# A change to a kernel

A Trainium2 kernel in raw Bass for eight cores. Each change is traced through the code before it is run; then its result is given, and at the end why.

## The inputs

From the reference program:

~~~python
kernel_name = 'mk_recurrent_d2_jaxref_1024_00ef1f'
~~~

The reference program's inputs, by name, type and shape, before any split over the cores:

~~~text
L0_attn_x: float32 [8, 2048, 1024]
L0_attn_W_in: float32 [1024, 2080]
L0_attn_w_conv: float32 [4, 1, 2080]
L0_attn_b_conv: float32 [2080]
L0_attn_theta: float32 [1, 1, 32, 32, 4]
L0_attn_decay_slopes: float32 [28]
L0_attn_anchor_slopes: float32 [4]
L0_attn_score_scale: float32 [32]
L0_attn_deriv_logits: float32 [3]
L0_attn_norm_scale: float32 [256]
L0_attn_W_re: float32 [128, 32]
L0_attn_W_im: float32 [128, 32]
L0_attn_W_out: float32 [1024, 1024]
L0_ffn_weight: float32 [1024, 1024]
L0_ffn_bias: float32 [1024]
L0_ffn_delta_w: float32 [1024, 32]
L0_ffn_delta_act: float32 [1]
L1_attn_Wqkv: float32 [3072, 1024]
L1_attn_bqkv: float32 [3072]
L1_attn_Wqa: float32 [1024, 1024]
L1_attn_bqa: float32 [1024]
L1_attn_Wka: float32 [1024, 1024]
L1_attn_bka: float32 [1024]
L1_attn_Wd: float32 [1024, 1024]
L1_attn_bd: float32 [1024]
L1_ffn_gate_w: float32 [8, 1024]
L1_ffn_wg: float32 [8, 1024, 256]
L1_ffn_wu: float32 [8, 1024, 256]
L1_ffn_wd: float32 [8, 256, 1024]
~~~

## The kernel

This version passes the check below. Parts that the changes do not touch are left out, as marked.

~~~python
import numpy as np
import ml_dtypes
import concourse.bass as bass
import concourse.mybir as mybir
from concourse.bass_utils import run_bass_kernel_spmd
F32 = mybir.dt.float32
BF16 = mybir.dt.bfloat16
U32 = mybir.dt.uint32
U16 = mybir.dt.uint16
AF = mybir.ActivationFunctionType
ALU = mybir.AluOpType
AX = mybir.AxisListType
BF16NP = ml_dtypes.bfloat16
T = 2048
D = 1024
NT = T // 128
ND = D // 128
MAGIC = float(np.float32(1.5 * 2 ** 23))
LN2 = float(np.log(2.0))
TWO_PI = float(2 * np.pi)
XW = ND * T + 128
ENGINES = ("sync", "tensor", "vector", "scalar", "gpsimd")
OWN = {"tensor": "te", "vector": "dve", "scalar": "act", "gpsimd": "gp"}
class KB:
    def __init__(self):
        self.nc = bass.Bass("TRN2", target_bir_lowering=False)
        self.H = {}
        self.q = {e: [] for e in ENGINES}
        self.counts = {}
        self.sb = {}
        self._ctx = []
        self.semnames = []
        self.passed = {e: {} for e in ENGINES}
        self.slots = []
    def din(self, name, shape, dt=F32):
        self.H[name] = self.nc.dram_tensor(name, list(shape), dt,
                                           kind="ExternalInput").ap()
        return self.H[name]
    def dout(self, name, shape, dt=F32):
        self.H[name] = self.nc.dram_tensor(name, list(shape), dt,
                                           kind="ExternalOutput").ap()
        return self.H[name]
    def dtmp(self, name, shape, dt=F32):
        self.H[name] = self.nc.dram_tensor(name, list(shape), dt,
                                           kind="Internal").ap()
        return self.H[name]
    def S(self, name, shape, dtype):
        cm = self.nc.sbuf_tensor(name, list(shape), dtype)
        h = cm.__enter__()
        self._ctx.append(cm)
        self.sb[name] = h
        return h
    def PSUM(self, name, shape=(128, 512), dtype=F32):
        cm = self.nc.psum_tensor(name, list(shape), dtype)
        h = cm.__enter__()
        self._ctx.append(cm)
        return h
    def sem(self, *names):
        self.semnames.extend(names)
    def marker(self):
        return len(self._ctx)
    def free_to(self, mark):
        while len(self._ctx) > mark:
            cm = self._ctx.pop()
            cm.__exit__(None, None, None)
    def do(self, eng, f):
        return (OWN[eng], self.op(eng, f, OWN[eng]))
    def need(self, eng, *toks):
        for t in toks:
            if t is not None and self.passed[eng].get(t[0], 0) < t[1]:
                self.passed[eng][t[0]] = t[1]
                self.wait(eng, t[0], t[1])
    def dma(self, eng, slot, f):
        if slot not in self.slots:
            self.slots.append(slot)
            self.sem(slot)
        if self.cnt(slot):
            self.need(eng, (slot, self.cnt(slot)))
        self.counts[slot] = self.cnt(slot) + 16
        self.q[eng].append(
            lambda E, _f=f, _s=slot: _f(E[eng]).then_inc(E["S"][_s], 16))
        return (slot, self.counts[slot])
    def barrier(self, name="ph", but=()):
        but = [t[0] for t in but]
        for s in ["te", "act", "dve", "gp"] + self.slots:
            if self.cnt(s) and s not in but:
                self.need("sync", (s, self.cnt(s)))
        v = self.op("sync", lambda e: e.nop(), name)
        for eng in ("tensor", "vector", "scalar", "gpsimd"):
            self.wait(eng, name, v)
        return v
    def op(self, eng, f, inc=None, n=1):
        if inc is None:
            self.q[eng].append(lambda E, _f=f: _f(E[eng]))
            return None
        self.counts[inc] = self.counts.get(inc, 0) + n
        v = self.counts[inc]
        self.q[eng].append(
            lambda E, _f=f, _s=inc, _n=n: _f(E[eng]).then_inc(E["S"][_s], _n))
        return v
    def cnt(self, sem):
        return self.counts.get(sem, 0)
    def wait(self, eng, sem, val):
        assert val <= self.cnt(sem), (sem, val, self.cnt(sem))
        self.q[eng].append(
            lambda E, _s=sem, _v=val: E[eng].wait_ge(E["S"][_s], _v))
    def finalize(self):
        nc = self.nc
        semctx = []
        S = {}
        for n in self.semnames:
            cm = nc.semaphore(n)
# ... lines 113 to 116 left out
        E = {"S": S}
        def runner(engname):
            def _run(eng):
                E[engname] = eng
                for f in self.q[engname]:
                    f(E)
            return _run
# ... lines 124 to 160 left out
def host_l0_inputs(inputs):
# ... lines 162 to 170 left out
    h["l0_wconv_sr"] = np.ascontiguousarray(np.tile(wc[:, 2048:2080].T, (4, 1)))
    h["l0_bconv_r"] = np.ascontiguousarray(
        inputs["L0_attn_b_conv"][:2048].reshape(16, 128).T)
    h["l0_bconv_sr"] = np.ascontiguousarray(np.tile(
        inputs["L0_attn_b_conv"][2048:2080].reshape(32, 1), (4, 1)))
    h["l0_slopes"] = np.ascontiguousarray(np.tile(np.concatenate(
        [inputs["L0_attn_decay_slopes"], inputs["L0_attn_anchor_slopes"]]
    ).reshape(32, 1), (4, 1)))
    h["l0_score"] = np.ascontiguousarray(np.tile(
# ... lines 180 to 219 left out
    kb = KB()
# ... lines 221 to 235 left out
    kb.PSALL = kb.PSUM("PS", (128, 4096))
# ... lines 237 to 256 left out
    kb.barrier(but=kb.t_pw + kb.t_d2)
# ... lines 258 to 260 left out
    do, need = kb.do, kb.need
# ... lines 262 to 277 left out
def emit_l0_ffn(kb):
    H, sb, do, need, dma = kb.H, kb.sb, kb.do, kb.need, kb.dma
    PS = kb.PSALL
    xn_fm, g0 = sb["xn_fm"], sb["g0"]
    NP = NT // 2
# ... lines 283 to 311 left out
    wv = H["L0_ffn_weight"].rearrange("(k n p) d -> k p n d", p=128, n=2)
    xv = H["x0"].rearrange("(k n p) d -> k p n d", p=128, n=2)
    def load_pair(n, after=None):
        src = wv[n] if n < 4 else xv[n - 4]
        need("sync", after)
        return dma("sync", f"s_xt{n % 3}", lambda e, _n=n, _s=src: e.dma_start(
            out=xt[_n % 3][:].rearrange("p (n d) -> p n d", n=2), in_=_s))
# ... lines 319 to 338 left out
    kb.t_wz = {n: emit_wz_load(kb, n, None) for n in range(3)}
# ... lines 340 to 353 left out
    t_sp = do("scalar", lambda e: e.activation(svec[:, 7:8], svec[:, 7:8], AF.Ln,
                                               bias=1.0, scale=1.0))
    def quant(src, out, n, f_s, wide, after, early=None, late=None):
        amax, scl, rs = qs[:, 0:64], qs[:, 64:128], qs[:, 128:192]
        s3 = src.rearrange("p (b k) -> p b k", k=32)
        a = qa[:, 0:2 * D]
        a3 = a.rearrange("p (b k) -> p b k", k=32)
# ... lines 361 to 424 left out
    def stats(p):
        n, L = p + 4, lst[:, p * 16:(p + 1) * 16]
        need("scalar", t_xt[n], t_init)
        for j in range(2):
            for k, fn in enumerate((AF.Identity, AF.Square)):
                need("scalar", t_junk[0])
                t = t_junk[0] = do("scalar", lambda e, _j=j, _k=k, _f=fn: e.activation(
                    junk[:], xt[n % 3][:, _j * D:(_j + 1) * D], _f, bias=0.0,
                    scale=1.0, accum_out=L[:, 2 * _k + _j:2 * _k + _j + 1]))
        t_raw[p] = t
    def moments(p):
        L = lst[:, p * 16:(p + 1) * 16]
# ... lines 437 to 454 left out
    def shift(p):
        L = lst[:, p * 16:(p + 1) * 16]
        need("vector", t_raw[p])
        t_stat[p] = do("vector", lambda e: e.tensor_tensor(
            L[:, 12:14], L[:, 4:6], L[:, 10:12], ALU.mult))
# ... lines 460 to 473 left out
        kb.t_xt_last = t_f
# ... lines 475 to 483 left out
    def first_norm():
        shift(0)
        normalize(0)
        moments(1)
# ... lines 488 to 630 left out
    WT = 512
# ... lines 632 to 689 left out
    def rows(name, dst, r0, src, after):
        need("sync", after)
        return [dma("sync", f"s_{name}{j}", lambda e, _j=j: e.dma_start(
            out=dst[r0:r0 + 32, _j * WT:(_j + 1) * WT],
            in_=src[_j * 32:(_j + 1) * 32, :])) for j in range(4)]
    kb.t_pw = rows("pw", sb["pw_bf"], 0, pw_r, t_w)
    kb.t_d2 = rows("dh", sb["d2"], 0, dh, t) + rows("dl", sb["d2"], 32, dl, t_d)
def emit_wz_load(kb, n, after):
    it, kind = n // 2, n % 2
    fc = it % 8 + 8 * kind
    kb.need("gpsimd", after)
    return kb.dma("gpsimd", f"s_wz{n % 3}", lambda e: e.dma_start(
        out=kb.sb[f"wz{n % 3}"][:], in_=kb.H["l0_wz"][fc]))
def emit_l0_attn(kb):
    H, sb, do, need, dma = kb.H, kb.sb, kb.do, kb.need, kb.dma
    PS = kb.PSALL
# ... lines 706 to 708 left out
    W = 1024
    two = range(2)
# ... lines 711 to 732 left out
    PY, PM = PS[:, 2048:3072], PS[:, 3072:4096]
    t_wz, t_wout = kb.t_wz, None
    ring = {"n": 0, "free": [None, None]}
    def pair():
        k = ring["n"] % 2
        ring["n"] += 1
        need("tensor", ring["free"][k])
        return k, PS[:, k * 1024:(k + 1) * 1024]
    NI = 16
# ... lines 742 to 831 left out
    def turn_1(s):
        it, m = divmod(s, 4)
        c, b = it % 8, it % 2
        th = thd[:, c * 4 + m:c * 4 + m + 1]
        need("scalar", t_xv[it], t_abs.get(s - 2))
        t_u[s] = do("scalar", lambda e: e.activation(
            frac[s % 2][:], xv[b][:], AF.Identity, bias=sb["magic"][:, 0:1],
            scale=th))
    def turn_2(s):
        need("vector", t_u[s])
        return do("vector", lambda e: e.tensor_scalar(
            out=frac[s % 2][:], in0=frac[s % 2][:], scalar1=MAGIC, scalar2=None,
            op0=ALU.subtract))
    def turn_3(s, t):
        it, m = divmod(s, 4)
        c, b = it % 8, it % 2
        th = thd[:, c * 4 + m:c * 4 + m + 1]
        need("vector", t)
        t_frac[s] = do("vector", lambda e: e.scalar_tensor_tensor(
            out=frac[s % 2][:], in0=xv[b][:], scalar=th, in1=frac[s % 2][:],
            op0=ALU.mult, op1=ALU.subtract))
        if m == 3:
            t_xvfree[b] = t_frac[s]
    def sincos(s):
        k = s % 2
        need("scalar", t_frac[s], t_mul.get(s - 2), t_afrfree[0])
        t_sin[s] = do("scalar", lambda e: e.activation(
            sn[k][:], frac[k][:], AF.Sin, bias=0.0, scale=TWO_PI))
        t_abs[s] = do("scalar", lambda e: e.activation(
            afr[:], frac[k][:], AF.Abs, bias=0.0, scale=1.0))
        need("scalar", t_abs[s])
        t_afrfree[0] = t_cos[s] = do("scalar", lambda e: e.activation(
            cn[k][:], afr[:], AF.Sin, bias=sb["halfpi"][:, 0:1], scale=-TWO_PI))
    def values(s, r):
        it = s // 4
        need("vector", t_cos[s], t_pp[it], t_vrfree[r])
        src = cn if r == 0 else sn
        t_mul[s] = do("vector", lambda e: e.tensor_tensor(
            vr[r][:], pp[it % 2][:], src[s % 2][:], ALU.mult))
        return t_mul[s]
# ... lines 872 to 886 left out
    def squares(s):
        k = s % 2
        need("scalar", t_scan[s], t_pe.get(s - 2))
        for r in two:
            t_sq[s] = do("scalar", lambda e, _r=r: e.activation(
                sq[_r][k][:], cs[_r][k][:], AF.Square, bias=0.0, scale=1.0))
# ... lines 893 to 926 left out
    def scale_of(it):
        need("scalar", t_msq[it], t_grfree[0], t_afrfree[0])
        t = do("scalar", lambda e: e.activation(afr[:], PM, AF.Ln, bias=0.0,
                                                scale=1.0 / 256.0))
        t_mfree[0] = t
        need("scalar", t)
        t_afrfree[0] = t_rn[it] = do("scalar", lambda e: e.activation(
            rn[:], afr[:], AF.Exp, bias=0.0, scale=-0.5))
# ... lines 935 to 950 left out
    def y_of(h, c):
        if h == 0:
            return yh[:, c * W:(c + 1) * W]
        if c < 2:
            return yhx[:, c * W:(c + 1) * W]
        return g0[:, (c - 2) * D:(c - 1) * D]
    def bufs(i):
        k = max(i - 7, 0) % 3
        return (*sums_x[k], k, i - 1 if i <= 7 else i - 3 if k == 0 or i > 9 else None)
    def load_x(i):
        _, x, k, last = bufs(i)
        if k:
            need("sync", t_frac[63], t_u[63], t_abs[63])
        need("sync", t_add.get(last))
        t_x[i] = dma("sync", f"s_xr{k}", lambda e: e.dma_start(out=x[:], in_=xr[i]))
# ... lines 966 to 979 left out
        if last is not None and last in t_store:
# ... lines 981 to 991 left out
    def sums(i):
        g, L = bufs(i)[0], lst1[:, i * 8:(i + 1) * 8]
        need("scalar", t_add[i], t_afrfree[0])
        t = do("scalar", lambda e: e.activation(
            afr[:], g[:], AF.Identity, bias=0.0, scale=1.0, accum_out=L[:, 0:1]))
        need("scalar", t)
        t_afrfree[0] = t_sum[i] = do("scalar", lambda e: e.activation(
            afr[:], g[:], AF.Square, bias=0.0, scale=1.0, accum_out=L[:, 1:2]))
    def moments(i):
        L = lst1[:, i * 8:(i + 1) * 8]
# ... lines 1002 to 1012 left out
    def inv_std(i):
        L = lst1[:, i * 8:(i + 1) * 8]
        need("scalar", t_rs[i])
        t = do("scalar", lambda e: e.activation(
            L[:, 4:5], L[:, 3:4], AF.Ln, bias=sb["epst"][:, 0:1], scale=1.0))
        need("scalar", t)
        t_rs[i] = do("scalar", lambda e: e.activation(
            L[:, 5:6], L[:, 4:5], AF.Exp, bias=0.0, scale=-0.5))
    def normalize(i):
        g, L = bufs(i)[0], lst1[:, i * 8:(i + 1) * 8]
        need("vector", t_rs[i], t_mul1[i], t_add[i])
        t = t_tp1[i] = do("vector", lambda e: e.tensor_scalar(
            out=g0[:, i * D:(i + 1) * D], in0=g[:], scalar1=L[:, 2:3],
            scalar2=L[:, 5:6], op0=ALU.add, op1=ALU.mult))
        need("sync", t, t_zmm[15 if i < 8 else 31])
        src = g0[:, i * D:(i + 1) * D].rearrange("p (c q) -> p c q", q=128)
        dst = bass.AP(xn_fm, i * 128, [[XW, 128], [T, ND], [1, 128]])
        t_tp[i] = dma("sync", f"s_tp{i % 4}", lambda e: e.dma_start_transpose(
            dst, src))
# ... lines 1032 to 1041 left out
    NS = 4 * NI
# ... lines 1043 to 1116 left out
def host_l1_consts():
    c = {}
    P = np.zeros((128, 128), BF16NP)
# ... lines 1120 to 1137 left out
    c["c_wmask"] = np.ascontiguousarray(np.tile(band, (1, 6)))
# ... lines 1139 to 1148 left out
    def chunks(wT, n):
        return np.ascontiguousarray(
            wT.reshape(8, 128, n, 128).transpose(2, 1, 0, 3).reshape(n, 128, 1024))
    def resident(wT):
        return np.ascontiguousarray(
            wT.reshape(8, 128, -1).transpose(1, 0, 2).reshape(128, -1))
# ... lines 1155 to 1175 left out
def emit_l1(kb):
    H, sb, do, need, dma = kb.H, kb.sb, kb.do, kb.need, kb.dma
    RQ = kb.S("RQ", (128, 8 * T), BF16)
    RK = kb.S("RK", (128, 8 * T), BF16)
    RV = kb.S("RV", (128, NT * 16 * 65), BF16)
# ... lines 1181 to 1194 left out
    kb.t_l1c = t_c
# ... lines 1196 to 1199 left out
    kb.t_l1i = do("vector", lambda e: e.memset(sb["ones64b"][:], 1.0))
# ... lines 1201 to 1204 left out
def emit_moe(kb):
    H, sb, do, need, dma = kb.H, kb.sb, kb.do, kb.need, kb.dma
    PS = kb.PSALL
    X, G = sb["xn_fm"], sb["g0"]
    inter = [sb["RQ"], sb["RK"]]
    wd = sb["RV"]
    two = range(2)
# ... lines 1212 to 1229 left out
    def load_wgu(e_, after):
        need("gpsimd", after)
        return dma("gpsimd", f"s_wgu{e_ % 2}", lambda e: e.dma_start(
            out=wgu[e_ % 2][:], in_=H["l1_wgu"][e_]))
    t_wgu = {0: kb.t_wgu0, 1: load_wgu(1, None)}
    t_wd = []
    def load_wd(k, after):
        need("gpsimd", after)
        t_wd.append(dma("gpsimd", f"s_wd{k}", lambda e: e.dma_start(
            out=wd[:, k * 4096:(k + 1) * 4096],
            in_=H["l1_wdn"][:, k * 4096:(k + 1) * 4096])))
# ... lines 1241 to 1243 left out
    LG = PS[:, 3584:3712]
# ... lines 1245 to 1273 left out
    t_m = dma("sync", "s_msk", lambda e: e.dma_start(
        out=bass.AP(H["masks"].tensor, 0, [[128, 128], [1, 128]]), in_=msk[:]))
    need("sync", t_m)
    def load_mask(e_, after):
        need("sync", after)
        return dma("sync", f"s_mb{e_ % 2}", lambda e: e.dma_start(
            out=mb[e_ % 2][:],
            in_=bass.AP(H["masks"].tensor, e_ * T, [[0, 128], [1, T]])))
    t_mb = {e_: load_mask(e_, None) for e_ in two}
    t_relu, t_um, t_int = {}, {-1: v}, {}
    for e_ in range(8):
        w = wgu[e_ % 2]
        need("tensor", t_wgu[e_])
        for tt in range(4):
# ... lines 1288 to 1290 left out
            for f in range(4):
                for dc in range(8):
                    g = (lambda e, _w=w, _f=f, _d=dc, _b=bb, _t=tt: e.matmul(
                        PS[:, _b + _f * 512:_b + (_f + 1) * 512],
                        _w[:, _d * 512 + _f * 128:_d * 512 + (_f + 1) * 128],
                        X[:, _d * T + _t * 512:_d * T + (_t + 1) * 512],
                        start=(_d == 0), stop=(_d == 7)))
                    t = (do("tensor", g) if f in (1, 3) and dc == 7
                         else kb.op("tensor", g))
                if f == 1:
# ... lines 1301 to 1304 left out
            need("vector", t, t_mb[e_], t_int.get(n - 1))
            v = t_um[n] = do("vector", lambda e, _b=bb, _e=e_, _t=tt: e.tensor_tensor(
                um[:].rearrange("p (d q) -> p d q", d=2),
                PS[:, _b + 1024:_b + 2048].rearrange("p (d q) -> p d q", d=2),
                mb[_e % 2][:, _t * 512:(_t + 1) * 512].unsqueeze(1)
                .broadcast_to([128, 2, 512]), ALU.mult))
            need("vector", v, t_relu[n])
            v = do("vector", lambda e, _n=n: e.tensor_tensor(
                um[:], um[:], rl[_n % 2][:], ALU.mult))
            need("vector", v)
            dst = bass.AP(inter[e_ // 4], (e_ % 4) * 2 * T + tt * 512,
                          [[8 * T, 128], [T, 2], [1, 512]])
            t_int[n] = do("vector", lambda e, _n=n, _d=dst: e.tensor_tensor(
                _d, um[:].rearrange("p (d q) -> p d q", d=2),
                rl[_n % 2][:].rearrange("p (d q) -> p d q", d=2), ALU.mult))
        if e_ == 1:
            need("vector", *t_b, kb.t_l1i)
            for k, nm in enumerate(("bvh", "bdh")):
                for r in (0, 32):
                    v = do("vector", lambda e, _k=k, _r=r, _n=nm: e.tensor_copy(
                        sb[_n][_r:_r + 1, :], bf_f[_r:_r + 1, _k * 1024:(_k + 1) * 1024]))
                need("vector", v)
                kb.t_bias1 = do("vector", lambda e, _k=k, _n=nm: e.tensor_tensor(
                    sb[_n][32:33, :], bf_f[32:33, _k * 1024:(_k + 1) * 1024],
                    sb[_n][32:33, :], ALU.subtract))
        if e_ + 2 < 8:
# ... lines 1331 to 1337 left out
    for i in range(NT):
        bb = 1024 * (i % 4)
        need("tensor", t_sil.get(i - 4), t_relu[30 + i % 2], t_um[30 + i % 2])
        for s in two:
            for kc in range(16):
                f = (lambda e, _i=i, _s=s, _k=kc, _b=bb: e.matmul(
                    PS[:, _b + _s * 512:_b + (_s + 1) * 512],
                    inter[_k // 8][:, (_k % 8) * T + _i * 128:
                                   (_k % 8) * T + (_i + 1) * 128],
                    wd[:, _k * 1024 + _s * 512:_k * 1024 + (_s + 1) * 512],
                    start=(_k == 0), stop=(_k == 15)))
                t = do("tensor", f) if (s, kc) == (1, 15) else kb.op("tensor", f)
        need("scalar", t)
        t_sil[i] = do("scalar", lambda e, _i=i, _b=bb: e.activation(
            G[:, _i * D:(_i + 1) * D], PS[:, _b:_b + 1024], AF.Silu,
            bias=0.0, scale=1.0))
    return [t_int[31], t_relu[31], t_um[31], t_gu], t, t_sil
def emit_attn(kb, t_gu, t_down, t_sil):
    H, sb, do, need, dma = kb.H, kb.sb, kb.do, kb.need, kb.dma
    PS = kb.PSALL
    X, G, RQ, RK, RV = sb["xn_fm"], sb["g0"], sb["RQ"], sb["RK"], sb["RV"]
    two = range(2)
    NW = 2
    A3 = kb.S("A3", (128, 3 * 3072), BF16)
    wp = [sb["wgu0"][:, i * 1024:(i + 1) * 1024] for i in range(NW)]
    mark = kb.marker()
    raw = [sb["wgu0"][:, 2048 + i * 1024:3072 + i * 1024] for i in two]
    sqr = [kb.S(f"sqr{i}", (128, 1024), BF16) for i in two]
    mark2 = kb.marker()
    cosf = kb.S("cosf", (128, T), BF16)
    sinf = kb.S("sinf", (128, T), BF16)
    wv = RK[:, 0:8192]
    rt = kb.S("rt", (128, 1024), BF16)
    need("sync", *t_gu)
    need("gpsimd", *t_gu)
    t_cos = [dma("sync", "s_" + n, lambda e, _n=n, _t=t: e.dma_start(
        out=_t[:], in_=H[_n][:, :])) for n, t in (("c_cosf", cosf), ("c_sinf", sinf))]
    def chunk(n):
        return n if n < 16 else 16 + (n - 16) // 2 + 8 * (n % 2 == 0)
    def load_wp(n, after):
        need("gpsimd", after)
        return dma("gpsimd", f"s_wp{n % NW}", lambda e: e.dma_start(
            out=wp[n % NW], in_=H["l1_wproj"][chunk(n)]))
    t_wp = {n: load_wp(n, None) for n in range(NW)}
    need("gpsimd", t_down)
    t_wv = [dma("gpsimd", f"s_wv{s}", lambda e, _s=s: e.dma_start(
        out=wv[:, _s * 4096:(_s + 1) * 4096], in_=H["l1_wv"][_s])) for s in two]
    need("tensor", *kb.t_l1c, kb.t_l1i, *[t_sil[i] for i in range(12, 16)])
    need("scalar", *kb.t_l1c, *t_gu)
    need("vector", t_down)
    st = {"raw": [None, None], "sqr": [None, None], "rt": None,
          "z": [None, None], "sq": [None, None], "rot": None, "nrm": None, "n": 0}
    late = []
    def project(oc, rhs, dst, col, rope):
        for hf in two:
            half(oc, hf, rhs, dst[:, (oc % 8) * T + hf * 1024:
                                  (oc % 8) * T + (hf + 1) * 1024], col, rope)
    def half(oc, hf, rhs, o, col, rope):
        w, p, n = wp[oc % NW], oc % 8, st["n"]
        st["n"] += 1
        b = n % 2
        need("tensor", t_wp[oc], st["z"][b])
        for s in two:
            for dc in range(8):
# ... lines 1402 to 1406 left out
                t = do("tensor", f) if (s, dc) == (1, 7) else kb.op("tensor", f)
        if hf == 1 and oc + NW < 32:
            t_wp[oc + NW] = load_wp(oc + NW, t)
        need("scalar", t, st["raw"][b])
        a = st["z"][b] = do("scalar", lambda e: e.activation(
            raw[b][:] if rope else o, PS[:, b * 1024:(b + 1) * 1024], AF.Identity,
            bias=sb["bproj"][:, oc:oc + 1], scale=1.0))
        def turn():
            v = a
            if rope:
                need("tensor", a, st["rot"])
                for s in two:
                    t = do("tensor", lambda e, _s=s: e.matmul(
                        PS[:, 2048 + _s * 512:2560 + _s * 512], sb["rot"][:],
                        raw[b][:, _s * 512:(_s + 1) * 512], start=True, stop=True))
                need("vector", t, *t_cos, st["rt"])
                v = st["rot"] = do("vector", lambda e: e.tensor_tensor(
                    rt[:], PS[:, 2048:3072], sinf[:, hf * 1024:(hf + 1) * 1024],
                    ALU.mult))
                v1 = do("vector", lambda e: e.tensor_tensor(
                    raw[b][:], raw[b][:], cosf[:, hf * 1024:(hf + 1) * 1024],
                    ALU.mult))
                need("vector", v, v1)
                v = do("vector", lambda e: e.tensor_tensor(o, raw[b][:], rt[:],
                                                           ALU.add))
                st["rt"] = st["raw"][b] = v
            need("scalar", v, st["sqr"][b])
            st["sq"][b] = do("scalar", lambda e: e.activation(
                sqr[b][:], o, AF.Square, bias=0.0, scale=1.0))
        def norm():
            need("tensor", st["sq"][b], st["nrm"])
            for s in two:
                t = do("tensor", lambda e, _s=s: e.matmul(
                    PS[0:16, 3072 + _s * 512:3584 + _s * 512],
                    sb["sel"][:, p * 16:(p + 1) * 16],
                    sqr[b][:, _s * 512:(_s + 1) * 512], start=True, stop=True))
            st["sqr"][b] = t
            need("vector", t)
            st["nrm"] = do("vector", lambda e: e.tensor_reduce(
                sb["mx"][:, col + 2 * p + hf:col + 2 * p + hf + 1],
                PS[0:16, 3072:4096], AX.X, ALU.max))
        if len(late) == 2:
            late.pop(0)[1]()
        if late:
            late[-1][0]()
        late.append((turn, norm))
    def settle_late():
        if len(late) == 2:
            late.pop(0)[1]()
        for f in late.pop(0):
            f()
    def bound(col, out):
        nm = sb["nm"]
        need("vector", st["nrm"])
        do("vector", lambda e: e.tensor_reduce(nm[:, 0:1], sb["mx"][:, col:col + 16],
                                               AX.X, ALU.max))
        v = do("vector", lambda e: e.tensor_reduce(
            nm[:, 1:2], sb["mx"][:, col + 16:col + 32], AX.X, ALU.max))
        need("vector", v)
        v = do("vector", lambda e: e.tensor_tensor(nm[:, 2:3], nm[:, 0:1],
                                                   nm[:, 1:2], ALU.mult))
        need("scalar", v)
        a = do("scalar", lambda e: e.activation(nm[:, 3:4], nm[:, 2:3], AF.Ln,
                                                bias=0.0, scale=1.0))
        need("scalar", a)
        a = do("scalar", lambda e: e.activation(nm[:, 4:5], nm[:, 3:4], AF.Exp,
                                                bias=sb["ln8"][:, 0:1], scale=0.5))
        need("vector", a)
        v = do("vector", lambda e: e.tensor_scalar(
            out=sb["dg16"][:], in0=sb["eye16"][:], scalar1=nm[:, 4:5], scalar2=-1.0,
            op0=ALU.mult, op1=ALU.mult))
        need("tensor", v)
        t = do("tensor", lambda e: e.matmul(PS[:, 3072:3088], sb["ones16"][:],
                                            sb["dg16"][:], start=True, stop=True))
        need("vector", t)
        return do("vector", lambda e: e.tensor_copy(out[:], PS[:, 3072:3088]))
    for oc in range(8):
        project(oc, lambda o: X[:, o:o + 512], RQ, 0, True)
    settle_late()
    t_one = do("vector", lambda e: e.memset(
        bass.AP(RV, 64, [[NT * 1040, 128], [65, NT * 16], [1, 1]]), 1.0))
    t_v = {}
    need("tensor", *t_wv, kb.t_bias1)
    for i in range(NT):
        b = i % 2
        need("tensor", st["z"][b], t_v.get(i - 2))
        for s in two:
            o = PS[:, b * 1024 + s * 512:b * 1024 + (s + 1) * 512]
            kb.op("tensor", lambda e, _o=o, _s=s: e.matmul(
                _o, sb["ones64b"][:], sb["bvh"][:, _s * 512:(_s + 1) * 512],
                start=True, stop=False))
            for dc in range(8):
                f = (lambda e, _o=o, _i=i, _s=s, _d=dc: e.matmul(
                    _o, X[:, _d * T + _i * 128:_d * T + (_i + 1) * 128],
                    wv[:, _s * 4096 + _d * 512:_s * 4096 + (_d + 1) * 512],
                    start=False, stop=(_d == 7)))
                t = do("tensor", f) if (s, dc) == (1, 7) else kb.op("tensor", f)
        eng = "scalar" if i % 2 else "vector"
        need(eng, t, t_one)
        dst = bass.AP(RV, i * 1040, [[NT * 1040, 128], [65, 16], [1, 64]])
        src = PS[:, b * 1024:(b + 1) * 1024].rearrange("p (h d) -> p h d", d=64)
        if eng == "scalar":
            t_v[i] = do(eng, lambda e, _d=dst, _s=src: e.activation(
                _d, _s, AF.Identity, bias=0.0, scale=1.0))
        else:
            t_v[i] = do(eng, lambda e, _d=dst, _s=src: e.tensor_copy(_d, _s))
    need("vector", t_v[15], t_v[14])
    st["z"] = [t_v[14], t_v[15]]
    for oc in range(8, 16):
        project(oc, lambda o: X[:, o:o + 512], RK, 16, True)
    settle_late()
    t_b1 = bound(0, sb["negb1"])
    kb.barrier()
    kb.free_to(mark2)
    wmask = X[:, 15360:15360 + 864]
    pw = [kb.S(f"pw{i}", (128, 6 * 256), BF16) for i in range(3)]
    rw = [kb.S(f"rw{i}", (128, 6), F32) for i in two]
    t_wm = dma("sync", "s_wmask", lambda e: e.dma_start(
        out=wmask, in_=H["c_wmask"][:, :]))
    def a3(p, o):
        return (X, p * 3072 + o, XW) if p < 5 else (A3, (p - 5) * 3072 + o, 9216)
    t_e, t_m, t_pv, t_n = {}, {}, {}, {}
    need("scalar", t_b1)
    need("vector", t_wm)
    groups = [(0, 6), (6, 12), (12, 16)]
    def win_scores(n):
        h, (j0, j1) = n // 3, groups[n % 3]
        p, r, b = h // 2, (h % 2) * 64, n % 2
        need("tensor", t_e.get(n - 2))
        for j in range(j0, j1):
            w = 144 if j < 15 else 128
            o = b * 1024 + ((j - j0) // 3) * 512 + ((j - j0) % 3) * 144
            t = do("tensor", lambda e, _o=o, _w=w, _j=j: e.matmul(
                PS[:, _o:_o + _w],
                RK[r:r + 64, p * T + _j * 128:p * T + (_j + 1) * 128],
                RQ[r:r + 64, p * T + _j * 128:p * T + _j * 128 + _w],
                start=True, stop=True, tile_position=(r, 0)))
        need("scalar", t, t_pv.get(n - 2))
        if j1 == 16:
            t = do("tensor", lambda e, _o=o + 128: e.matmul(
                PS[:, _o:_o + 16], RK[r:r + 64, p * T + 15 * 128:p * T + 16 * 128],
                RQ[r:r + 64, p * T + 15 * 128:p * T + 15 * 128 + 16],
                start=True, stop=True, tile_position=(r, 0)))
            need("scalar", t)
        k = j1 - j0
        for c0, nb, nj in ((0, 2, 3),) if k == 6 else ((0, 1, 3), (3, 1, 1)):
            t_e[n] = do("scalar", lambda e, _c=c0, _b=nb, _j=nj: e.activation(
                bass.AP(pw[n % 3], _c * 256, [[1536, 128], [768, _b], [256, _j], [1, 144]]),
                bass.AP(PS, b * 1024 + (_c // 3) * 512,
                        [[4096, 128], [512, _b], [144, _j], [1, 144]]), AF.Exp,
                bias=sb["negb1"][:, h:h + 1], scale=0.125))
        need("vector", t_e[n])
        p3 = pw[n % 3][:, 0:k * 256].rearrange("p (j c) -> p j c", c=256)[:, :, 0:144]
        t_m[n] = do("vector", lambda e: e.tensor_tensor(
            p3, p3, wmask[:, 0:k * 144].rearrange("p (j c) -> p j c", c=144), ALU.mult))
    def win_values(n):
        h, (j0, j1) = n // 3, groups[n % 3]
        p, r, b = h // 2, h % 2, n % 2
        ob = 2048 + 512 * b
        need("tensor", t_m[n], t_n.get(n - 2))
        for j in range(j0, j1):
            o = ob + (j - j0) * 65
            v = RV[:, j * 1040 + h * 65:j * 1040 + (h + 1) * 65]
            f = (lambda e, _o=o, _j=j, _v=v: e.matmul(
                PS[:, _o:_o + 65], pw[n % 3][:, (_j - j0) * 256:(_j - j0) * 256 + 128],
                _v, start=True, stop=(_j == 0)))
            t = do("tensor", f) if j == 0 else kb.op("tensor", f)
            if j > 0:
                src = (pw[n % 3][:, (j - j0) * 256 - 128:(j - j0) * 256] if j > j0
                       else pw[(n - 1) % 3][:, 5 * 256 + 128:6 * 256])
                v = RV[:, (j - 1) * 1040 + h * 65:(j - 1) * 1040 + (h + 1) * 65]
                t = do("tensor", lambda e, _o=o, _p=src, _v=v: e.matmul(
                    PS[:, _o:_o + 65], _p, _v, start=False, stop=True))
        t_pv[n] = t
        k = j1 - j0
        O3 = PS[:, ob:ob + k * 65].rearrange("p (j d) -> p j d", d=65)
        need("vector", t, t_n.get(n - 2))
        v = do("vector", lambda e: e.reciprocal(
            rw[b][:, 0:k], O3[:, :, 64:65].rearrange("p j d -> p (j d)")))
        need("vector", v)
        ten, o, w = a3(p, j0 * 192 + r * 128)
        dst = bass.AP(ten, o, [[w, 128], [192, k], [1, 64]])
        t_n[n] = do("vector", lambda e: e.tensor_tensor(
            dst, O3[:, :, 0:64], rw[b][:, 0:k].unsqueeze(2).broadcast_to([128, k, 64]),
            ALU.mult))
        if n % 6 == 5:
            ten, o, w = a3(p, 0)
            need("gpsimd", t_n[n], *t_af[-2:])
            for hf in two:
                for r in two:
                    g = do("gpsimd", lambda e, _r=r, _h=hf: e.tensor_copy(
                        bass.AP(sb["wgu0"], 2048 + _h * 1024 + _r * 64,
                                [[4096, 128], [128, 8], [1, 64]]),
                        bass.AP(ten, o + _h * 1536 + _r * 128,
                                [[w, 128], [192, 8], [1, 64]])))
                need("sync", g)
                src = raw[hf].rearrange("p (i q) -> p i q", q=128)
                d = RQ[:, p * T + hf * 1024:p * T + (hf + 1) * 1024].rearrange(
                    "p (i q) -> p i q", q=128)
                t_af.append(dma("sync", f"s_af{p}{hf}", lambda e, _d=d, _s=src:
                                e.dma_start_transpose(_d, _s)))
    t_af = []
    for k in range(3):
        do("vector", lambda e, _k=k: e.memset(pw[_k][:], 0.0))
    for ten, w, k in ((X, XW, 80), (A3, 9216, 48)):
        t_ones = do("vector", lambda e, _t=ten, _w=w, _k=k: e.memset(
            bass.AP(_t, 64, [[_w, 128], [192, _k], [1, 64]]), 1.0))
    need("scalar", t_ones)
    win_scores(0)
    for n in range(48):
        if n + 1 < 48:
            win_scores(n + 1)
        win_values(n)
    kb.free_to(mark)
    NB = 3
    NP = 5
    pt = [kb.S(f"pt{i}", (128, 1024), BF16)[:] for i in two] + raw
    pt.append(X[:, 15360:16384])
    nf = [kb.S(f"nf{i}", (128, 512), F32) for i in two]
    rf = [kb.S(f"rf{i}", (128, 512), F32) for i in two]
# ... lines 1627 to 1631 left out
    half2 = kb.S("half2", (128, 2), F32)
    wdT = RQ[:, 0:8192]
    yio = RQ[:, 8192:16384].bitcast(F32)
    xo = [yio[:, i * 2048:i * 2048 + 1024] for i in two]
    yo = [yio[:, i * 2048 + 1024:i * 2048 + 2048] for i in two]
    QA, KA = RK, RV
    x1v = H["x1"].rearrange("(n p) d -> n p d", p=128)
    outv = H["out"].rearrange("(n p) d -> n p d", p=128)
    old = [t_e[46], t_e[47], t_m[46], t_m[47], t_pv[46], t_pv[47], t_n[46], t_n[47],
           *t_af]
    need("vector", *old)
    need("scalar", *old)
    do("vector", lambda e: e.memset(hb[:], 0.0))
    v = do("vector", lambda e: e.memset(half2[:], 0.0))
    need("vector", v)
    for r in two:
        do("vector", lambda e, _r=r: e.memset(
            half2[_r * 64:_r * 64 + 64, _r:_r + 1], 1.0))
        do("vector", lambda e, _r=r: e.memset(
            hb[_r * 64:_r * 64 + 64, _r * 64:_r * 64 + 64], 1.0))
    t_set = do("vector", lambda e: e.memset(onesf, 1.0))
    need("tensor", *t_af, t_n[47], t_n[46], t_e[46], t_e[47], t_set, t_ones)
    ring = {"n": 0}
    t_x = {}
    def buf():
        k = ring["n"]
        ring["n"] += 1
        if k >= NB:
            need("tensor", *t_x[k - NB])
        return k, (k % NB) * 1024
    t_ev, t_s2, t_nm, t_red, t_nb, t_nb1 = {}, {}, {}, {}, {}, {}
    def unit(u):
        p, j = divmod(u, 8)
        n = 16 + u // 4
        k, base = buf()
        if u < 64:
            w = wp[n % NW]
            need("tensor", t_wp[n])
            for dc in range(8):
                f = (lambda e, _d=dc: e.matmul(
                    PS[:, base:base + 512], w[:, _d * 128:(_d + 1) * 128],
                    RQ[:, _d * T + (u % 4) * 512:_d * T + (u % 4 + 1) * 512],
                    start=(_d == 0), stop=(_d == 7)))
                t = do("tensor", f) if dc == 7 else kb.op("tensor", f)
            if u % 4 == 3 and n + NW < 32:
                t_wp[n + NW] = load_wp(n + NW, t)
            t_unit[0] = t
            dst = (KA if j < 4 else QA)[:, p * T + (u % 4) * 512:
                                        p * T + (u % 4 + 1) * 512]
            need("vector", t)
            t_ev[u] = do("vector", lambda e: e.tensor_scalar(
                out=dst, in0=PS[:, base:base + 512],
                scalar1=sb["bproj"][:, chunk(n):chunk(n) + 1], scalar2=None,
                op0=ALU.add))
            t_x[k] = (t_ev[u],)
            unit_sq.append((u, dst))
        if u > 0:
            need("tensor", t_s2[u - 1])
            t_nm[u - 1] = t = do("tensor", lambda e: e.matmul(
                PS[:, base + 512:base + 1024], hb[:], sq2[(u - 1) % 2][:],
                start=True, stop=True))
            need("vector", t, t_nb1.get((u - 1) // 8 - 2))
            c = ((u - 1) // 8 % 2) * 8 + (u - 1) % 8
            t_red[u - 1] = do("vector", lambda e: e.tensor_reduce(
                nmx[:, c:c + 1], PS[:, base + 512:base + 1024], AX.X, ALU.max))
            t_x[k] = (t_red[u - 1],)
    t_unit = [None]
    unit_sq = []
    def settle_square():
        while unit_sq:
            u, dst = unit_sq.pop()
            need("scalar", t_ev[u], t_nm.get(u - 2))
            t_s2[u] = do("scalar", lambda e: e.activation(
                sq2[u % 2][:], dst, AF.Square, bias=0.0, scale=1.0))
    def bound_1(p):
        c = (p % 2) * 8
        need("vector", t_red[8 * p + 7])
        for k in two:
            v = do("vector", lambda e, _k=k: e.tensor_reduce(
                nbt[:, _k:_k + 1], nmx[:, c + 4 * _k:c + 4 * _k + 4], AX.X, ALU.max))
        t_nb1[p] = v
        need("vector", v)
        v = do("vector", lambda e: e.tensor_tensor(
            nbt[:, 2:3], nbt[:, 0:1], nbt[:, 1:2], ALU.mult))
        need("scalar", v)
        a = do("scalar", lambda e: e.activation(nbt[:, 3:4], nbt[:, 2:3], AF.Ln,
                                                bias=0.0, scale=1.0))
        need("scalar", a)
        a = do("scalar", lambda e: e.activation(nbt[:, 4:5], nbt[:, 3:4], AF.Exp,
                                                bias=0.0, scale=0.5))
        need("vector", a)
        t_nb[p] = do("vector", lambda e: e.tensor_scalar(
            out=nbt[:, 6:8], in0=half2[:], scalar1=nbt[:, 4:5],
            scalar2=-0.125 / 64.0, op0=ALU.mult, op1=ALU.mult))
    def bound_2(p):
        k, base = buf()
        need("tensor", t_nb[p])
        t = do("tensor", lambda e: e.matmul(PS[:, base:base + 2], onesf,
                                            nbt[:, 6:8], start=True, stop=True))
        need("vector", t)
        v = do("vector", lambda e: e.tensor_copy(
            sb["negb2"][:, 2 * p:2 * p + 2], PS[:, base:base + 2]))
        t_x[k] = (v,)
        t_b2[p] = v
# ... lines 1736 to 1741 left out
    t_fin = {}
    def scores(p, b, k2):
        slots = [buf() for _ in two]
        blocks, o = [], 0
        need("tensor", t_ev[8 * p + 7])
        for kt in (2 * k2, 2 * k2 + 1):
            off = max(0, kt - 4 * b) * 128
            w = 512 - off
            if o // 512 != (o + w - 1) // 512:
                o = 512
            blocks.append((kt, off, w, o))
            for r, (k, base) in enumerate(slots):
                t_sc[r] = do("tensor", lambda e, _k=kt, _o=base + o, _f=off, _w=w,
                             _r=64 * r: e.matmul(
                                 PS[:, _o:_o + _w],
                                 KA[_r:_r + 64, p * T + _k * 128:p * T + (_k + 1) * 128],
                                 QA[_r:_r + 64, p * T + b * 512 + _f:
                                    p * T + b * 512 + _f + _w],
                                 start=True, stop=True, tile_position=(_r, 0)))
            o += w
        out = []
        for r, (k, base) in enumerate(slots):
            g = npt[0] % NP
            npt[0] += 1
            need("scalar", t_sc[r], t_pt[g], t_b2[p])
            tok = do("scalar", lambda e, _g=g, _o=o, _b=base, _h=2 * p + r:
                     e.activation(
                         pt[_g][:, 0:_o], PS[:, _b:_b + _o], AF.Exp,
                         bias=sb["negb2"][:, _h:_h + 1], scale=0.125))
            t_x[k] = (tok,)
            if 2 * k2 >= 4 * b:
                need("vector", tok)
                for _, _, _, o1 in blocks:
                    tok = do("vector", lambda e, _g=g, _o=o1: e.tensor_tensor(
                        pt[_g][:, _o:_o + 128], pt[_g][:, _o:_o + 128],
                        sb["cmask"][:], ALU.mult))
            out.append((2 * p + r, b, g, blocks, tok))
        return out
    def weigh(h, b, g, blocks, tok):
        p, r = h // 2, h % 2
        ob = 3072 + 512 * r
        need("tensor", tok)
        for kt, off, w, o in blocks:
            ten, a0, wid = a3(p, kt * 192 + r * 64)
            sta = ten[:, a0:a0 + 128]
            if kt == 0:
                need("tensor", t_bank[r])
            last = kt == 4 * b + 3
            t = do("tensor", lambda e, _s=sta, _o=o, _w=w, _f=off, _t=kt,
                   _l=last: e.matmul(
                       PS[:, ob + _f:ob + _f + _w], _s, pt[g][:, _o:_o + _w],
                       start=(_t == 0), stop=_l))
        t_pt[g] = t
        if last:
            q = nfin[0] // 2 % 2
            nfin[0] += 1
            n0, d0 = (0, 64) if r == 0 else (64, 0)
            need("vector", t, t_nf[q])
            v = do("vector", lambda e: e.tensor_copy(
                nf[q][n0:n0 + 64, :], PS[n0:n0 + 64, ob:ob + 512]))
            need("scalar", v, t_nf[q])
            t_bank[r] = do("scalar", lambda e: e.activation(
                rf[q][n0:n0 + 64, :], PS[d0:d0 + 64, ob:ob + 512], AF.Ln,
                bias=0.0, scale=1.0))
            if r == 1:
                need("scalar", t_bank[1])
                unscaled.append((b, p, q, do("scalar", lambda e: e.activation(
                    rf[q][:], rf[q][:], AF.Exp, bias=0.0, scale=-1.0))))
    unscaled = []
    def settle_scale():
        while unscaled:
            b, p, q, t = unscaled.pop()
            need("vector", t)
            t_fin[(b, p)] = t_nf[q] = do("vector", lambda e: e.tensor_tensor(
                QA[:, p * T + b * 512:p * T + (b + 1) * 512], nf[q][:], rf[q][:],
                ALU.mult))
    t_y, t_o, t_x1 = {}, {}, {}
    order_y = []
    def dense(i, s):
        b, c = i // 4, i % 4
        if s == 0:
            order_y.append(i)
        n = len(order_y) - 1
        y, x = yo[n % 2], xo[n % 2]
        prev = order_y[n - 2] if n > 1 else None
        if s == 0:
            need("sync", t_y.get(prev), t_unit[0])
            t_x1[i] = dma("sync", f"s_xo{n % 2}", lambda e: e.dma_start(
                out=x, in_=x1v[i]))
        k, base = buf()
        need("tensor", t_fin[(b, 7)], t_wdT[0])
        o = PS[:, base:base + 512]
        kb.op("tensor", lambda e: e.matmul(
            o, sb["ones64b"][:], sb["bdh"][:, s * 512:(s + 1) * 512],
            start=True, stop=False))
        for p in range(8):
            a = p * T + b * 512 + c * 128
            f = (lambda e, _p=p, _a=a: e.matmul(
                o, QA[:, _a:_a + 128],
                wdT[:, _p * 1024 + s * 512:_p * 1024 + (s + 1) * 512],
                start=False, stop=(_p == 7)))
            t = do("tensor", f) if p == 7 else kb.op("tensor", f)
        need("vector", t, t_o.get(prev))
        if n < 2:
            need("vector", t_unit[0])
        v = do("vector", lambda e: e.tensor_tensor(
            y[:, s * 512:(s + 1) * 512], o,
            G[:, i * D + s * 512:i * D + (s + 1) * 512], ALU.mult))
        t_x[k] = (v,)
        need("vector", v, t_x1[i])
        t_y[i] = do("vector", lambda e: e.tensor_tensor(
            y[:, s * 512:(s + 1) * 512], y[:, s * 512:(s + 1) * 512],
            x[:, s * 512:(s + 1) * 512], ALU.add))
        if s == 1:
            need("sync", t_y[i])
            t_o[i] = dma("sync", f"s_out{n % 2}", lambda e: e.dma_start(
                out=outv[i], in_=y))
    t_wdT = [None]
    for u in range(10):
        unit(u)
        settle_square()
        if u == 8:
            bound_1(0)
        if u == 9:
            bound_2(0)
    steps = [(p, 3, k2) for p in range(8) for k2 in range(8)]
    steps += [(p, b, k2) for p in range(8) for b in (2, 0) for k2 in range(2 * b + 2)]
    steps += [(p, 1, k2) for p in range(8) for k2 in range(4)]
    halves = {72 + 7 * j: (12 + j // 2, j % 2) for j in range(8)}
    halves.update({130 + 15 * j // 8: (8 * (j < 8) + j // 2 % 4, j % 2)
                   for j in range(16)})
    held = []
    for s, (p, b, k2) in enumerate(steps):
        u = s + 10
        if u <= 64:
            unit(u)
        if u == 64:
            need("gpsimd", t_unit[0])
            t_wdT[0] = dma("gpsimd", "s_wdT", lambda e: e.dma_start(
                out=wdT, in_=H["l1_wdT"][:, :]))
        if s in halves:
            dense(*halves[s])
        fresh = scores(p, b, k2)
        settle_square()
        settle_scale()
        if u % 8 == 0 and u <= 64:
            bound_1(u // 8 - 1)
        if u % 8 == 1 and 8 < u <= 65:
            bound_2(u // 8 - 1)
        for args in held:
            weigh(*args)
        held = fresh
    for args in held:
        weigh(*args)
    settle_scale()
    done = set(halves.values())
    for i in (0, 1, 2, 3, 4, 5, 6, 7):
        for s in two:
            if (i, s) not in done:
                dense(i, s)
    need("sync", *[t_o[i] for i in order_y[-2:]])
def kernel(**inputs):
    consts = host_consts()
    consts.update(host_l1_consts())
    x = np.ascontiguousarray(inputs["L0_attn_x"])
    base = {}
    base.update(host_l0_inputs(inputs))
    base.update(host_l1_inputs(inputs))
    shapes = {k: v.shape for k, v in base.items()}
    base.update({k: np.ascontiguousarray(v) for k, v in consts.items()})
    in_maps = []
    for c in range(8):
# ... lines 1914 to 1916 left out
    kb = build(consts, shapes)
# ... lines 1918 to 1921 left out
~~~

## The check

Each version is built for the chip and then run in the instruction-level simulator with its race detector on. The run must end, and the outputs must be finite and agree with the reference within bounds. A version can fail by a data race, a semaphore race, a deadlock, NaN or inf, wrong values, a read of memory that it has not written, or a refusal by the build. The simulator fills memory that was never written with NaN and refuses most reads of bytes that still belong to an earlier tile.

## Change 1, to the kernel above

~~~diff
--- before.py
+++ after.py
@@ -1366,7 +1366,7 @@
     mark2 = kb.marker()
     cosf = kb.S("cosf", (128, T), BF16)
     sinf = kb.S("sinf", (128, T), BF16)
-    wv = RK[:, 0:8192]
+    wv = A3[:, 0:8192]
     rt = kb.S("rt", (128, 1024), BF16)
     need("sync", *t_gu)
     need("gpsimd", *t_gu)
@@ -1379,7 +1379,6 @@
         return dma("gpsimd", f"s_wp{n % NW}", lambda e: e.dma_start(
             out=wp[n % NW], in_=H["l1_wproj"][chunk(n)]))
     t_wp = {n: load_wp(n, None) for n in range(NW)}
-    need("gpsimd", t_down)
     t_wv = [dma("gpsimd", f"s_wv{s}", lambda e, _s=s: e.dma_start(
         out=wv[:, _s * 4096:(_s + 1) * 4096], in_=H["l1_wv"][_s])) for s in two]
     need("tensor", *kb.t_l1c, kb.t_l1i, *[t_sil[i] for i in range(12, 16)])
@@ -1445,16 +1444,11 @@
             st["nrm"] = do("vector", lambda e: e.tensor_reduce(
                 sb["mx"][:, col + 2 * p + hf:col + 2 * p + hf + 1],
                 PS[0:16, 3072:4096], AX.X, ALU.max))
-        if len(late) == 2:
+        if len(late) == 3:
             late.pop(0)[1]()
         if late:
             late[-1][0]()
         late.append((turn, norm))
-    def settle_late():
-        if len(late) == 2:
-            late.pop(0)[1]()
-        for f in late.pop(0):
-            f()
     def bound(col, out):
         nm = sb["nm"]
         need("vector", st["nrm"])
@@ -1482,10 +1476,24 @@
         return do("vector", lambda e: e.tensor_copy(out[:], PS[:, 3072:3088]))
     for oc in range(8):
         project(oc, lambda o: X[:, o:o + 512], RQ, 0, True)
-    settle_late()
+    for oc in range(8, 16):
+        project(oc, lambda o: X[:, o:o + 512], RK, 16, True)
+    def window_buffers():
+        kb.free_to(mark2)
+        for i in range(3):
+            kb.S(f"pw{i}", (128, 6 * 256), BF16)
+        for i in two:
+            kb.S(f"rw{i}", (128, 6), F32)
+        need("vector", st["rt"])
+        for i in range(3):
+            do("vector", lambda e, _i=i: e.memset(sb[f"pw{_i}"][:], 0.0))
+        need("sync", st["sqr"][0])
+        return dma("sync", "s_wmask", lambda e: e.dma_start(
+            out=sqr[0][:, 0:864], in_=H["c_wmask"][:, :]))
     t_one = do("vector", lambda e: e.memset(
         bass.AP(RV, 64, [[NT * 1040, 128], [65, NT * 16], [1, 1]]), 1.0))
     t_v = {}
+    t_b1 = None
     need("tensor", *t_wv, kb.t_bias1)
     for i in range(NT):
         b = i % 2
@@ -1501,6 +1509,14 @@
                     wv[:, _s * 4096 + _d * 512:_s * 4096 + (_d + 1) * 512],
                     start=False, stop=(_d == 7)))
                 t = do("tensor", f) if (s, dc) == (1, 7) else kb.op("tensor", f)
+        if i == 0:
+            late.pop(0)[1]()
+            late[-1][0]()
+        elif late:
+            late.pop(0)[1]()
+        elif t_b1 is None:
+            t_b1 = bound(0, sb["negb1"])
+            t_wm = window_buffers()
         eng = "scalar" if i % 2 else "vector"
         need(eng, t, t_one)
         dst = bass.AP(RV, i * 1040, [[NT * 1040, 128], [65, 16], [1, 64]])
@@ -1510,22 +1526,13 @@
                 _d, _s, AF.Identity, bias=0.0, scale=1.0))
         else:
             t_v[i] = do(eng, lambda e, _d=dst, _s=src: e.tensor_copy(_d, _s))
-    need("vector", t_v[15], t_v[14])
-    st["z"] = [t_v[14], t_v[15]]
-    for oc in range(8, 16):
-        project(oc, lambda o: X[:, o:o + 512], RK, 16, True)
-    settle_late()
-    t_b1 = bound(0, sb["negb1"])
-    kb.barrier()
-    kb.free_to(mark2)
-    wmask = X[:, 15360:15360 + 864]
-    pw = [kb.S(f"pw{i}", (128, 6 * 256), BF16) for i in range(3)]
-    rw = [kb.S(f"rw{i}", (128, 6), F32) for i in two]
-    t_wm = dma("sync", "s_wmask", lambda e: e.dma_start(
-        out=wmask, in_=H["c_wmask"][:, :]))
+    pw, rw, wmask = [sb[f"pw{i}"] for i in range(3)], [sb["rw0"], sb["rw1"]], sqr[0]
+    need("tensor", st["rt"], t_v[14], t_v[15])
+    need("scalar", st["rt"])
+    need("vector", t)
     def a3(p, o):
         return (X, p * 3072 + o, XW) if p < 5 else (A3, (p - 5) * 3072 + o, 9216)
-    t_e, t_m, t_pv, t_n = {}, {}, {}, {}
+    t_e, t_m, t_pv, t_n, t_ones = {}, {}, {}, {}, {}
     need("scalar", t_b1)
     need("vector", t_wm)
     groups = [(0, 6), (6, 12), (12, 16)]
@@ -1580,6 +1587,10 @@
         t_pv[n] = t
         k = j1 - j0
         O3 = PS[:, ob:ob + k * 65].rearrange("p (j d) -> p j d", d=65)
+        if n % 6 == 0:
+            ten, o, w = a3(p, 64)
+            t_ones[p] = do("vector", lambda e: e.memset(
+                bass.AP(ten, o, [[w, 128], [192, 16], [1, 64]]), 1.0))
         need("vector", t, t_n.get(n - 2))
         v = do("vector", lambda e: e.reciprocal(
             rw[b][:, 0:k], O3[:, :, 64:65].rearrange("p j d -> p (j d)")))
@@ -1606,12 +1617,6 @@
                 t_af.append(dma("sync", f"s_af{p}{hf}", lambda e, _d=d, _s=src:
                                 e.dma_start_transpose(_d, _s)))
     t_af = []
-    for k in range(3):
-        do("vector", lambda e, _k=k: e.memset(pw[_k][:], 0.0))
-    for ten, w, k in ((X, XW, 80), (A3, 9216, 48)):
-        t_ones = do("vector", lambda e, _t=ten, _w=w, _k=k: e.memset(
-            bass.AP(_t, 64, [[_w, 128], [192, _k], [1, 64]]), 1.0))
-    need("scalar", t_ones)
     win_scores(0)
     for n in range(48):
         if n + 1 < 48:
@@ -1650,7 +1655,7 @@
         do("vector", lambda e, _r=r: e.memset(
             hb[_r * 64:_r * 64 + 64, _r * 64:_r * 64 + 64], 1.0))
     t_set = do("vector", lambda e: e.memset(onesf, 1.0))
-    need("tensor", *t_af, t_n[47], t_n[46], t_e[46], t_e[47], t_set, t_ones)
+    need("tensor", *t_af, t_n[47], t_n[46], t_e[46], t_e[47], t_set, t_ones[7])
     ring = {"n": 0}
     t_x = {}
     def buf():
@@ -1864,29 +1869,30 @@
             bound_1(0)
         if u == 9:
             bound_2(0)
-    steps = [(p, 3, k2) for p in range(8) for k2 in range(8)]
-    steps += [(p, b, k2) for p in range(8) for b in (2, 0) for k2 in range(2 * b + 2)]
-    steps += [(p, 1, k2) for p in range(8) for k2 in range(4)]
-    halves = {72 + 7 * j: (12 + j // 2, j % 2) for j in range(8)}
-    halves.update({130 + 15 * j // 8: (8 * (j < 8) + j // 2 % 4, j % 2)
-                   for j in range(16)})
+    steps = [(p, b, k2) for p in range(8) for b in (3, 2) for k2 in range(2 * b + 2)]
+    steps += [(p, b, k2) for b in (0, 1) for p in range(8) for k2 in range(2 * b + 2)]
+    halves = {114 + 45 * j // 23: ((12, 8, 0)[j // 8] + j // 2 % 4, j % 2)
+              for j in range(24)}
     held = []
+    u = 9
     for s, (p, b, k2) in enumerate(steps):
-        u = s + 10
-        if u <= 64:
-            unit(u)
-        if u == 64:
-            need("gpsimd", t_unit[0])
-            t_wdT[0] = dma("gpsimd", "s_wdT", lambda e: e.dma_start(
-                out=wdT, in_=H["l1_wdT"][:, :]))
+        fresh_unit = (s + 1) * 8 // 14 > s * 8 // 14 and u < 65
+        if fresh_unit:
+            u += 1
+            if u <= 64:
+                unit(u)
+            if u == 64:
+                need("gpsimd", t_unit[0])
+                t_wdT[0] = dma("gpsimd", "s_wdT", lambda e: e.dma_start(
+                    out=wdT, in_=H["l1_wdT"][:, :]))
         if s in halves:
             dense(*halves[s])
         fresh = scores(p, b, k2)
         settle_square()
         settle_scale()
-        if u % 8 == 0 and u <= 64:
+        if fresh_unit and u % 8 == 0:
             bound_1(u // 8 - 1)
-        if u % 8 == 1 and 8 < u <= 65:
+        if fresh_unit and u % 8 == 1 and u > 9:
             bound_2(u // 8 - 1)
         for args in held:
             weigh(*args)
~~~

### Trace

1. The diff, hunk by hunk.
 - `wv` moves from `RK[:, 0:8192]` to `A3[:, 0:8192]`, and gpsimd's `need("gpsimd", t_down)` goes.
 - `late` grows to three entries; `settle_late` goes.
 - The RK projections (oc 8..15) run before the V loop. The last turn, the norms, `bound` and a new `window_buffers` (pw0..2, rw, mask DMA into `sqr[0]`) run inside the V loop.
 - `kb.barrier()` goes; needs on `st["rt"]`, `t_v[14]`, `t_v[15]` and `t` replace it.
 - The ones memset moves from two whole-buffer memsets to one per head pair in `win_values`, at `n % 6 == 0`. `t_ones` becomes a dict, and scalar's wait on it goes.
 - `steps` and `halves` are re-ordered; units advance 8 per 14 steps.

2. Is `A3` safe to load this early? Gpsimd still waits for `*t_gu`: `t_int[31]`, `t_relu[31]`, `t_um[31]` and a gate/up matmul token. The same set guards `cosf`, which lies in the same freed area. The down matmuls read RQ, RK and RV, none of which is A3, so dropping `t_down` costs gpsimd nothing here. Lines of emit_moe that allocate are left out. RK and RQ are written by vector, which keeps `need("vector", t_down)`.

3. Does `late` of three break the two-buffer rings? In half n the order is norm n-3, turn n-1, append n. Turn n-1 writes `sqr[(n-1)%2]` after `st["sqr"]`, set by norm n-3, same parity, just emitted. Norm n-3 reads `st["sq"]` of its parity, set by turn n-3 and not yet replaced. `raw[b]` for half n waits for the add of turn n-2, emitted in half n-1. Closed.

4. V loop drain. After 32 halves `late` holds 29, 30, 31, with turn 31 outstanding. At i=0: norm 29, then turn 31. At i=1: norm 30. At i=2: norm 31. At i=3: `bound` and `window_buffers`. From i=4 `t_b1` is set, so nothing repeats. `t` inside the helpers is local, so `need(eng, t, t_one)` still names the V matmul. PS 0..2047 is guarded by `st["z"][b]` and `t_v[i-2]`; norms use 3072..4095. Every wait names a token already emitted, so emission order rules out a cycle.

5. What did the barrier protect? pw and rw lie on cosf, sinf and rt; vector waits `st["rt"]`, the last add, before `memset(pw)`. Scalar's first Exp into `pw[0]` has no direct wait on those memsets. It waits for a win_scores matmul, and tensor waited for `t_v[14]`, a vector copy later than the memsets on the same counted semaphore. The mask DMA waits for norm 30, the last reader of `sqr[0]`, and `0:864` fits 1024 columns. PS 2048..3071 is guarded by `need("tensor", st["rt"], ...)`. Vector waits the last V matmul before it writes X or A3. All closed.

6. The moved ones memset.
 `ten, o, w = a3(p, 64)`
 `t_ones[p] = do("vector", lambda e: e.memset(bass.AP(ten, o, [[w, 128], [192, 16], [1, 64]]), 1.0))`
 When is this lambda called? `do` calls `op`, which only appends to `self.q[eng]`; the queue runs from `runner` in finalize, after `win_values` has returned. The lambda has no default arguments, so it reads the final values of `ten`, `o`, `w` in that call. Is any rebound later in the same call? Yes:
 `ten, o, w = a3(p, j0 * 192 + r * 128)`
 then `dst = bass.AP(ten, o, ...)`, built at once. The `n % 6 == 5` rebinding does not run in this call.

7. Numbers. n=0: h=0, j0=0, r=0, p=0, so the final o is 0, not 64. n=6: h=2, p=1, final o = 3072, not 3136. n=30: h=10, p=5, A3, final o = 0, not 64. n=42: h=14, p=7, final o = 6144, not 6208. In every pair the first group has j0=0 and r=0, so every memset lands 64 columns low. It writes 1.0 into the numerator slot 0..63 of all 16 blocks.

8. Is that overwritten or harmful? The memset precedes `t_n[n]` on vector, with a wait on the later reciprocal between them, and n, n+1, n+2 refill slots 0..63 of blocks 0..15. The numerators therefore come out right. Slots 64..127 receive no ones from anybody: the two old memsets are removed, and `t_n` writes only offsets 0 and 128 of each 192.

9. What do slots 64..127 hold? For p < 5, X is `xn_fm`, the normalized input that the projections and V matmuls just read, signed values. For p 5..7, A3 holds V weights below column 8192, and from 8192 nothing under the name A3 except numerators. For p=7, blocks from j=11 on (6144 + 2112 + 64 = 8320 and up) have an unwritten middle slot.

10. Who reads them? `weigh` takes `ten[:, a0:a0 + 128]` with a0 = a3(p, kt*192 + r*64): for r=0 numerator then ones, for r=1 ones then numerator. The 64 "ones" rows become the denominator in PS, and scalar takes `AF.Ln` of `PS[d0:d0 + 64, ob:ob + 512]`. With ones, a sum of Exp results is positive. With X activations it is a signed weighted sum over keys; over 64 rows and 512 queries a substantial share should be negative.

11. Order of arrival. Steps start with p=0, b=3 (k2 0..7), whose Ln runs around step 8, reading X. p=7, where unwritten A3 columns would be read, starts at step 98. Ln of a negative argument is NaN; Exp with scale -1 keeps it, and the product goes into QA and on to `dense`. So a non-finite value comes ahead of the unwritten read.

12. Remaining places: schedule. 8*14 = 112 steps, then 16 and 32, 160 in all. Unit u = 8p+9 is emitted at s = 14p-1, before scores of p at 14p need `t_b2[p]` and `t_ev[8p+7]`. u=64 comes at s=96, before the first dense at 114. `t_fin[(3,7)]` exists by 107, `(2,7)` by 113 against j=8 at 129, `(0,7)` by 129 against j=16 at 145. The last half is at 114+45 = 159. No missing key.

13. Weighing. Synchronization around the removed barrier holds along transitive waits. The fault is the late-bound `o`, certain on every schedule: the denominator columns are never set to one. Its first visible effect should be Ln of negative sums in head pair 0, giving NaN; merely wrong finite values, or the later unwritten A3 read, rank behind it.

Verdict before the run: it produces NaN or inf (chance of passing: 4 in 100).

### Result

The version produced NaN or inf.

~~~text
NonfiniteError: dt.float32@PS_set+265216:[[4096, 64], [1, 512]]_acted has 16101 nan elements, 49.1363525390625%
~~~

## Trying a fix

Steps 6, 7 and 10 found it. Offset 265216 is 64 * 4096 + 3072: partitions 64 to 127 at `ob` 3072, the `r == 0` denominators under Ln; 16101 of 64 * 512 values are NaN. Binding `ten`, `o`, `w` as lambda defaults restores the ones.

~~~diff
--- before.py
+++ after.py
@@ -1590,6 +1590,6 @@
         if n % 6 == 0:
             ten, o, w = a3(p, 64)
-            t_ones[p] = do("vector", lambda e: e.memset(
-                bass.AP(ten, o, [[w, 128], [192, 16], [1, 64]]), 1.0))
+            t_ones[p] = do("vector", lambda e, _t=ten, _o=o, _w=w: e.memset(
+                bass.AP(_t, _o, [[_w, 128], [192, 16], [1, 64]]), 1.0))
         need("vector", t, t_n.get(n - 2))
         v = do("vector", lambda e: e.reciprocal(
~~~

Each memset now covers the middle 64 columns of its 16 blocks, at 64, 3136 and so on; the last ends inside the pair's 3072 columns. Vector already waits for the last V matmul, and tensor waits for `t_ones[7]`, so no new wait is needed. The later gpsimd lambdas read the final `a3(p, 0)`, as intended. The risk is a race that the NaN hid, around the removed barrier or the new step order; the recount finds none. Chance of passing: 89 in 100.

The patched version passed the check.

The run confirms the forecast: the defaults cure the fault, and no second one shows in the simulator; the patched version was not run on a chip. The patch adds no wait and gives up nothing: early weight loads, the loop without a barrier and the new step order all stay.

## Why change 1 failed

The deciding rule is in the code: `do` only queues, and `runner` calls each lambda in finalize, so a captured name has whatever value the enclosing call left in it. Before the change, the removed memset took its tensor, width and count as the defaults `_t`, `_w`, `_k` and its offset as the constant 64, so no later assignment could move it. A chip would be harmed too, since the emitted instruction carries the wrong address (not run).

The trace in hindsight. The forecast before the first run was right: steps 6 to 8 decided it. The offsets (0, 3072, 0, 6144), the 8320, and the step counts 112 and 160 recount correctly.

Step 9 tells what A3 holds when it is read; before that, the misplaced ones of p = 7 also land above column 8192, from column 6144 + 11·192 = 8256, before the numerators overwrite them.

Step 2 rests on left-out lines: which matmul `t_gu` names and what area A3 shares. Step 10's "substantial share" was an estimate; the message bears it out with nearly half. That the failing pair is 0 is likely; the message gives no pair. The pass of the patched version bears out steps 3 to 5 and 12 for this check.

The unwritten A3 slots are a second effect of the same offset; in the patched version the memset writes them.

To carry over. When an instruction is queued as a lambda and run later, check every name it captures for a later rebinding in the enclosing function, a loop's next turn included, and recompute its operands with the final values.
